# A change to a kernel

A Trainium2 kernel in raw Bass. Each change is traced through the code before it is run; then its result is given, and at the end why.

## The inputs

From the reference program:

~~~python
kernel_name = 'mk_audio_tower_d2_tok_audfeat256_r4_0c0dd4'
~~~

The reference program's inputs, by name, type and shape:

~~~text
x: float32 [64, 375, 16]
L0_tok_W: float32 [64, 256]
L0_tok_b: float32 [64]
L0_tok_gamma: float32 [64]
L0_tok_beta: float32 [64]
L0_attn_Wq: float32 [64, 64]
L0_attn_Wk: float32 [32, 64]
L0_attn_Wv: float32 [32, 64]
L0_attn_Wo: float32 [64, 64]
L0_ffn_gate_w: float32 [64, 8]
L0_ffn_gate_b: float32 [8]
L0_ffn_W1: float32 [8, 64, 128]
L0_ffn_b1: float32 [8, 128]
L0_ffn_W2: float32 [8, 128, 64]
L0_ffn_b2: float32 [8, 64]
L1_attn_x_mix: float32 [6, 64]
L1_attn_W_r: float32 [64, 64]
L1_attn_W_k: float32 [64, 64]
L1_attn_W_v: float32 [64, 64]
L1_attn_W_o: float32 [64, 64]
L1_attn_A_w: float32 [64, 64]
L1_attn_B_w: float32 [64, 64]
L1_attn_b_w: float32 [64]
L1_attn_A_a: float32 [64, 64]
L1_attn_B_a: float32 [64, 64]
L1_attn_b_a: float32 [64]
L1_attn_A_g: float32 [64, 128]
L1_attn_B_g: float32 [128, 64]
L1_attn_k_k: float32 [64]
L1_attn_k_a: float32 [64]
L1_attn_r_k: float32 [64]
L1_attn_gn_w: float32 [64]
L1_attn_gn_b: float32 [64]
L1_ffn_route_id: int32 [64]
L1_ffn_Wi: float32 [128, 64]
L1_ffn_bi: float32 [128]
L1_ffn_Wr: float32 [2, 16, 128, 128]
L1_ffn_br: float32 [2, 16, 128]
L1_ffn_Ws: float32 [2, 1, 128, 128]
L1_ffn_bs: float32 [2, 1, 128]
L1_ffn_Wo: float32 [64, 128]
L1_ffn_bo: float32 [64]
~~~

## The kernel

This version passes the check below. Parts that the changes do not touch are left out, as marked.

~~~python
import numpy as np
import concourse.bass as bass
from concourse import mybir
from contextlib import ExitStack
B, S_IN, F_IN = 64, 375, 16
PATCH, STRIDE, D = 16, 8, 64
T = (S_IN - PATCH) // STRIDE + 1
NH, NKV, HD = 8, 4, 8
E, HID = 8, 128
NR = 16
NL = 2
C = 4
PP = B // 2 // C
W = PP * T
LEVELS = (2, 4, 8, 16)
DECAY = -0.6065306597126334
SS_SCALE = 2.0 ** 20
NEG = -1.0e30
GROUPS = [
    [("tokA", 64), ("tokB", 64), ("mean", 128), ("vecs", 36)],
    [("wq", 128), ("wqr", 128), ("wk", 128), ("wkr", 128), ("wv", NKV * HD), ("cosq", T), ("sinq", T),
     ("cosk", T), ("sink", T), ("headmask", NH), ("identf", 128), ("identd", T), ("wo", 128)],
    [("gw", E), ("gb", E), ("tri", E * E), ("b1", E), ("w1", E * HID), ("w2", E * D), ("b2", 128)],
    [("Wr", 128), ("Wk", 128), ("Wvf", 128), ("Wvt", 64), ("Aw", 128), ("Bw", 128), ("Aa", 128), ("Ba", 128),
     ("Ag", 128), ("Bg", 64), ("Wo", 128), ("reset", W), ("mask4", 4 * T), ("maskL", T), ("negm1", T),
     ("negm1T", T), ("eye2", 2 * T), ("levels", len(LEVELS) * 2 * T), ("row32", 1)],
    [("Wi", 128), ("Ws", NL * 128), ("WoT", 64), ("Rb", NL * 128)],
]
COL, GROUP_OF, N_CONST = {}, {}, 0
GROUP_RANGE = []
# ... lines 31 to 36 left out
    GROUP_RANGE.append((_start, N_CONST))
VECS = ["tok_b", "gamma", "beta", "b_w", "b_a", "k_k", "k_a", "r_k", "gn_w", "gn_b", "bi", "bo",
        "eps_ln", "eps_gn", "zero", "ten_ln2", "mix0", "mix1", "mix2", "mix3", "mix4", "mix5", "eidx", "shared",
        "cw_mid", "cw_low", "rb_mid", "rb_low", "feat0", "feat1", "tok0", "tok1", "early0", "early1"]
H_, N_ = 0, W
def slot(i):
    return i * W
QBD_, KX_, VD_ = 5 * W, 8 * W, 16 * W
PB_ = VD_ + PP * 2 * NKV * 18
PT_ = PB_ + 512
XT_ = PT_ + 512
CH = T // 1 + 1
M4_, L_, TT_, U_, Y_ = slot(11), slot(9), slot(3), slot(19), slot(3)
KR_, X_, VT_, LT_, TB_, SA_ = ((slot(1), slot(17)), (slot(5), slot(7)), (slot(1), slot(17)), (slot(10), slot(15)),
                               (slot(5), slot(7)), (slot(5), slot(19)))
WG1_ = slot(19) + PP * D
ARENA = WG1_ + 2 * PP * 128
CW_ = slot(13) + 160
SEMS = """rb_steps r_steps g_steps cst0 cst1 cst2 cst3 cst4 cst_bf ids psum0 init oneka rb_split
r_id r_oh wsI
tok_mm tok_y h0 ln_mean ln_xc ln_sq ln_var ln_log ln_rs ln_out
q_mm q_mul q_sum q_bd k_mm k_mul k_sum kx v_mm vd s_mm s_max s_sub s_exp pt_mm pt_ev pv_mm o_rec att
attT_mm attT wo_mm h1
gate_mm g_sub g_exp g_cmp cw cwT_mm c_hi c_r c_mid cwT b2_mm b2_add
hid_mm gelu y_mm cwb y_mul acc
delta xi rk_mm rk vw_mm vw aw_mm aw_aa aw_sg ab_mm ab g_hid g_sig gg_mm gg cs ep em kk0 kk_sq kk_mm kk_cl kk_ln kk_rs
kk bt0 bt tk kp kt kr1 krr krb bon0 bon_mm bon vt_mm vt
m_mm m_ev lv1 tt1 ltb ttb lt32 sab x_mm x_ev t_mm t_ev u_mm u_ev y_mm2 y_ev z_mm z_ev w_mm sa o_mm o_ev
gn_a gn_b2 gn_g ro_mm h3 f_mm f_relu r_mm r_relu fo_mm fo out_done""".split()
LNS = ["lt", "l1", "l2", "l3", "gn", "l4"]
SEMS += [f"x{c}" for c in range(C)] + [f"wg{l}_{c}" for l in range(NL) for c in range(C)]
def norm_steps(k):
    return [("mean", k, 0.6), ("var", k, 0.6)]
STEPS = [("tok", 0, 1.3)] + norm_steps(0) + norm_steps(1) + [("q", 0, 1.2), ("k", 0, 1.2), ("v", 0, 1.6)]
for _i in range(PP):
    STEPS += [("s", _i, 0.8), ("t", _i, 0.4), ("pvb" if _i % 2 else "pva", _i, 0.3)]
STEPS += [("attT", 0, 0.8), ("wo", 0, 0.6)] + norm_steps(2) + [("gate", 0, 0.4), ("cwT", 0, 0.8), ("b2", 0, 0.6)]
for _i in range(E):
    STEPS += [("hid", _i, 1.2), ("y", _i, 0.8)]
STEPS += norm_steps(3) + [("rk", 0, 1.2), ("vw", 0, 1.2), ("aw", 0, 1.2), ("ab", 0, 0.6), ("gh", 0, 1.2), ("gg", 0, 0.6),
                          ("kk", 0, 0.6), ("bon", 0, 0.6), ("m", 0, 2.5), ("m", 1, 2.5),
                          ("vt", 0, 1.2)]
for _i in range(len(LEVELS)):
    STEPS += [("lx", _i, 1.3), ("lt", _i, 2.4)]
STEPS += [("u", 0, 1.8), ("y2", 0, 1.8), ("z", 0, 1.8), ("w", 0, 1.8), ("o", 0, 2.6)] + norm_steps(4)
STEPS += [("ro", 0, 0.6)] + norm_steps(5) + [("f", 0, 1.2), ("r", 0, 4.5), ("r", 1, 4.5), ("fo", 0, 0.6)]
def schedule():
    keyed, at = [], 0.0
    for n, (name, i, us) in enumerate(STEPS):
        for c in range(C):
            keyed.append((at + SKEW[c], n, c, name, i))
        at += us
    return [(name, i, c) for _, _, c, name, i in sorted(keyed)]
SKEW = (0.0, 0.0, 0.0, 0.0)
ORDER = schedule()
COUNT = {}
for _name, _i, _c in ORDER:
    COUNT[_name, _i, _c] = 1 + sum(1 for key in COUNT if key[0] == _name)
def audio_tower(nc, xT, consts, masks_bf, route, wr, out):
    fp32, bf16, i32 = mybir.dt.float32, mybir.dt.bfloat16, mybir.dt.int32
    ALU, ACT, AX = mybir.AluOpType, mybir.ActivationFunctionType, mybir.AxisListType
    ctx = ExitStack()
    with ctx:
        def sb(name, shape, dt):
            return ctx.enter_context(nc.sbuf_tensor(name, shape, dt))
        sem = {n: ctx.enter_context(nc.semaphore(n)) for n in SEMS}
        K = sb("K", [128, N_CONST], fp32)
        KB = sb("KB", [128, 128 + T + E * 128], bf16)
# ... lines 105 to 109 left out
        oneh = sb("oneh", [3 * (NR + 1), B], bf16)
        rb_split = sb("rb_split", [3 * (NR + 1), 2, NL * 128], bf16)
        smax = sb("smax", [128, C, NH], fp32)
        orec = sb("orec", [128, C, 2 * NH], fp32)
        oneka = sb("oneka", [128, 1], fp32)
        PS = ctx.enter_context(nc.psum_tensor("PS", [128, 2 * C, 512], fp32))
        def k(name, lo=0, hi=None, p0=0, p1=128):
            o, w = COL[name]
            return K[p0:p1, o + lo:o + (w if hi is None else hi)]
        def vec(name):
            o = COL["vecs"][0] + VECS.index(name)
            return K[:, o:o + 1]
        def a(c, off, n=W, p0=0, p1=128):
            return arena[p0:p1, c, off:off + n]
        def pair(ap, t=T):
            return ap.rearrange("q (p t) -> q p t", t=t)
        def bank(c, b, n=W, lo=0, p0=0, p1=128):
            return PS[p0:p1, 2 * c + b, lo:lo + n]
        def both(c, n=W):
            return PS[:, 2 * c:2 * c + 2, 0:n]
        def over_pairs(ap, n=PP):
            return ap.unsqueeze(1).broadcast_to([ap.shape[0], n, ap.shape[1]])
        def half(c, off, j, lo, n, rows=T):
            return arena[64 * j:64 * j + rows, c, off + lo:off + lo + n]
        def halves(ap):
            return ap.rearrange("q (b w) -> q b w", b=2)
        def to_bank(c, b, n, j, i, rows):
            return PS[64 * j:64 * j + rows, 2 * c + b, n * i:n * i + n]
        def m2(c):
            return a(c, M4_, 4 * W).rearrange("q (p u t) -> q p u t", u=4, t=T)[:, :, 2, :]
        def part_bf(c, i):
            return a(c, slot(i), W // 2).bitcast(bf16)
        rtmp = a(0, ARENA - 4 * B, 4 * B, 0, 1).rearrange("q (r b) -> q r b", b=B)
        identb, maskb, selb = KB[:, 0:128], KB[:, 128:128 + T], KB[:, 128 + T:]
        LN_EXP = "natural_log_exp_and_others"
        NORM_SLOTS = {p: (slot(2), slot(3)) for p in LNS}
# ... lines 146 to 148 left out
        def _(sp):
            def load_consts(g):
                lo, hi = GROUP_RANGE[g]
                sp.dma_start(K[:, lo:hi], consts[:, lo:hi]).then_inc(sem[f"cst{g}"], 16)
# ... lines 153 to 175 left out
            for c in range(C):
                sp.wait_ge(sem["fo"], c + 1)
                sp.dma_start(out[:, c * W:(c + 1) * W], a(c, slot(6))).then_inc(sem["out_done"], 16)
            sp.wait_ge(sem["out_done"], 16 * C)
        @block.gpsimd
        def _(pool):
            g = nc.gpsimd
            for c in range(C):
                g.memset(a(c, QBD_, 3 * W), 0.0)
                g.memset(a(c, VD_, PP * 2 * NKV * 18 + 512), 0.0).then_inc(sem["init"], 1)
            pool.wait_ge(sem["cst4"], 16)
            pool.wait_ge(sem["cst1"], 16)
            for l in range(NL):
                ws = k("Ws", 128 * l, 128 * l + 128)
                g.tensor_tensor(ws, ws, k("identf"), ALU.add).then_inc(sem["wsI"], 1)
            for name, i, c in ORDER:
                n = COUNT[name, i, c]
                if name == "q":
                    pool.wait_ge(sem["q_mul"], n)
                    g.tensor_tensor(a(c, slot(2)), a(c, slot(2)), a(c, slot(3)), ALU.add).then_inc(sem["q_sum"], 1)
                elif name == "k":
                    pool.wait_ge(sem["k_mul"], n)
# ... lines 198 to 210 left out
                    pool.wait_ge(sem["kk"], n)
# ... lines 212 to 234 left out
        def _(act):
            s = nc.scalar
            loaded = [None]
            def tables(name):
                if loaded[0] != name:
                    s.preload_act_table_set(name)
                    loaded[0] = name
            tables(LN_EXP)
            act.wait_ge(sem["cst0"], 16)
            for name, i, c in ORDER:
# ... lines 245 to 252 left out
                elif name == "var":
# ... lines 254 to 258 left out
                    act.wait_ge(sem["ln_log"], n)
                    s.activation(a(c, sq), a(c, sq), ACT.Exp, scale=-0.5).then_inc(sem["ln_rs"], 1)
                elif name == "q":
                    if c == 0:
                        act.wait_ge(sem["init"], C)
                    act.wait_ge(sem["q_sum"], n)
                    for j in range(2):
                        r0, r1 = 64 * j, 64 * j + 64
                        qb = a(c, QBD_, PP * 128, r0, r1).rearrange("q (p t) -> q p t", t=128)
                        last = s.copy(qb[:, :, 64 * j:64 * j + T], pair(a(c, slot(2), W, r0, r1)))
                    last.then_inc(sem["q_bd"], 1)
                elif name == "s":
                    pb = a(c, PB_, 512).rearrange("q (h t) -> q h t", t=64)[:, :, 0:T]
                    tables(LN_EXP)
                    act.wait_ge(sem["s_sub"], n)
                    s.activation(pb, pb, ACT.Exp).then_inc(sem["s_exp"], 1)
                elif name == "t":
                    act.wait_ge(sem["pt_mm"], n)
                    s.copy(a(c, PT_, 512).rearrange("q (r t) -> q r t", t=64)[:, :, 0:T],
                           bank(c, 1, 512).rearrange("q (r t) -> q r t", t=64)[:, :, 0:T]).then_inc(sem["pt_ev"], 1)
                elif name == "attT":
                    act.wait_ge(sem["attT_mm"], n)
                    s.copy(a(c, slot(4)), bank(c, 0)).then_inc(sem["attT"], 1)
                elif name == "gate":
                    tables(LN_EXP)
                    act.wait_ge(sem["g_sub"], n)
                    s.activation(a(c, slot(9), PP * E), a(c, slot(9), PP * E), ACT.Exp).then_inc(sem["g_exp"], 1)
                elif name == "cwT":
                    act.wait_ge(sem["cwT_mm"], n)
                    s.copy(part_bf(c, 10), bank(c, 1)).then_inc(sem["c_hi"], 1)
                    act.wait_ge(sem["c_r"], n)
                    s.copy(part_bf(c, 11), a(c, slot(5))).then_inc(sem["c_mid"], 1)
                elif name == "hid":
                    tables("gelu_and_others")
                    act.wait_ge(sem["hid_mm"], n)
                    s.activation(halves(a(c, slot(6), 2 * W)), both(c), ACT.Gelu,
                                 bias=k("b1", i, i + 1)).then_inc(sem["gelu"], 1)
                elif name == "y":
                    act.wait_ge(sem["y_mm"], n)
# ... lines 298 to 300 left out
                    s.copy(halves(a(c, slot(9), 2 * W)), both(c)).then_inc(sem["rk"], 1)
# ... lines 302 to 305 left out
                    s.activation(a(c, slot(12)), bank(c, 1), ACT.Tanh).then_inc(sem["vw"], 1)
# ... lines 307 to 322 left out
                    s.copy(a(c, slot(16)), bank(c, 0)).then_inc(sem["gg"], 1)
# ... lines 324 to 349 left out
                    last.then_inc(sem["vt"], 1)
# ... lines 351 to 371 left out
                    s.activation(a(c, SA_[0], 512), a(c, Y_, 512), ACT.Copy, scale=vec("tok0")).then_inc(sem["sab"], 1)
# ... lines 373 to 383 left out
        def _(dve):
# ... lines 385 to 390 left out
            def route_ids():
                rows = 3 * (NR + 1)
                dve.wait_ge(sem["ids"], 32)
                v.tensor_scalar(rtmp[:, 0, :], rid[:], 0.0, None, ALU.is_ge).then_inc(sem["r_steps"], 1)
                v.tensor_scalar(rtmp[:, 1, :], rid[:], float(NR - 1), None, ALU.is_le).then_inc(sem["r_steps"], 1)
                v.tensor_scalar(rtmp[:, 2, :], rid[:], float(-NR), None, ALU.add).then_inc(sem["r_steps"], 1)
                v.tensor_scalar(oneh[:], ridb[:], vec("eidx")[0:rows, :], vec("shared")[0:rows, :],
                                ALU.is_equal, ALU.max).then_inc(sem["r_oh"], 1)
                dve.wait_ge(sem["r_steps"], 2)
                v.tensor_tensor(rtmp[:, 3, :], rtmp[:, 0, :], rtmp[:, 1, :], ALU.mult).then_inc(sem["r_steps"], 1)
                dve.wait_ge(sem["r_steps"], 4)
                v.tensor_tensor(rtmp[:, 0, :], rtmp[:, 3, :], rtmp[:, 2, :], ALU.mult).then_inc(sem["r_steps"], 1)
                dve.wait_ge(sem["r_steps"], 5)
                v.tensor_scalar(ride[:], rtmp[:, 0, :], float(NR), None, ALU.add).then_inc(sem["r_id"], 1)
                dve.wait_ge(sem["cst4"], 16)
                rb = k("Rb", 0, NL * 128, 0, rows)
                hi, out_ = rb_split[:, 0, :], rb_split[:, 1, :]
                v.tensor_copy(hi, rb).then_inc(sem["rb_steps"], 1)
                dve.wait_ge(sem["rb_steps"], 1)
                v.scalar_tensor_tensor(out=rb, in0=hi, scalar=vec("rb_mid")[0:rows, :], in1=rb, op0=ALU.mult,
                                       op1=ALU.add).then_inc(sem["rb_steps"], 1)
                dve.wait_ge(sem["rb_steps"], 2)
                v.tensor_copy(hi, rb).then_inc(sem["rb_steps"], 1)
                dve.wait_ge(sem["rb_steps"], 3)
                v.scalar_tensor_tensor(out=out_, in0=hi, scalar=vec("rb_low")[0:rows, :], in1=rb, op0=ALU.mult,
                                       op1=ALU.add).then_inc(sem["rb_split"], 1)
            small = PP * E
            for name, i, c in ORDER:
# ... lines 419 to 455 left out
                elif name == "v":
                    if c == 0:
                        dve.wait_ge(sem["init"], C)
                    dve.wait_ge(sem["v_mm"], n)
                    for hh in range(2):
                        r0, r1 = 64 * hh, 64 * hh + 64
                        ones = a(c, VD_, PP * 2 * NKV * 18, r0, r1).rearrange("q (r u) -> q r u", u=18)
                        v.memset(ones[:, :, 9 * hh + 8:9 * hh + 9], 1.0)
                        for j in range(2):
                            vd = a(c, VD_, PP * 2 * NKV * 18, r0, r1).rearrange("q (p j g u) -> q p j g u", j=2, g=NKV,
                                                                                u=18)
                            last = v.tensor_copy(vd[:, :, j, :, 9 * hh:9 * hh + HD],
                                                 bank(c, j, PP * NKV * HD, 0, r0, r1).rearrange(
                                                     "q (p g d) -> q p g d", g=NKV, d=HD))
                    last.then_inc(sem["vd"], 1)
                    if c == 0:
                        route_ids()
                elif name == "s":
                    sc = bank(c, 0).rearrange("q (h t) -> q h t", t=T)
                    dve.wait_ge(sem["s_mm"], n)
                    v.tensor_reduce(smax[:, c, :], sc, AX.X, ALU.max).then_inc(sem["s_max"], 1)
                    dve.wait_ge(sem["s_max"], n)
                    v.tensor_tensor(a(c, PB_, 512).rearrange("q (h t) -> q h t", t=64)[:, :, 0:T], sc,
                                    smax[:, c, :].unsqueeze(2).broadcast_to([128, NH, T]),
                                    ALU.subtract).then_inc(sem["s_sub"], 1)
                elif name == "pvb":
                    o = bank(c, 0, 2 * NH * 9, W).rearrange("q (r u) -> q r u", u=9)
                    dve.wait_ge(sem["pv_mm"], n)
                    v.reciprocal(orec[:, c, :].unsqueeze(2), o[:, :, HD:HD + 1]).then_inc(sem["o_rec"], 1)
                    dve.wait_ge(sem["o_rec"], n)
                    v.tensor_tensor(a(c, slot(2) + (i - 1) * D, 2 * D).rearrange("q (r d) -> q r d", d=HD),
                                    o[:, :, 0:HD], orec[:, c, :].unsqueeze(2).broadcast_to([128, 2 * NH, HD]),
                                    ALU.mult).then_inc(sem["att"], 1)
                elif name == "wo":
                    dve.wait_ge(sem["wo_mm"], n)
                    v.tensor_tensor(a(c, H_), a(c, H_), bank(c, 1), ALU.add).then_inc(sem["h1"], 1)
                elif name == "gate":
                    if c == 0:
                        dve.wait_ge(sem["cst2"], 16)
                    lg = a(c, slot(9), small).rearrange("q (p e) -> q p e", e=E)
                    mx, sm = a(c, slot(9) + small, PP), a(c, slot(9) + 2 * small, PP)
                    cnt, cw = a(c, slot(9) + 3 * small, small), a(c, slot(9) + 4 * small, small)
                    gt, eq = a(c, slot(10), small * E), a(c, slot(12), small * E)
                    other = lg.unsqueeze(2).broadcast_to([128, PP, E, E])
                    self_ = lg.unsqueeze(3).broadcast_to([128, PP, E, E])
                    dve.wait_ge(sem["gate_mm"], n)
                    v.tensor_tensor(lg, bank(c, 0, small).rearrange("q (p e) -> q p e", e=E), over_pairs(k("gb")),
                                    ALU.add).then_inc(sem["g_steps"], 1)
                    dve.wait_ge(sem["g_steps"], 9 * (n - 1) + 1)
                    v.tensor_reduce(mx, lg, AX.X, ALU.max).then_inc(sem["g_steps"], 1)
                    dve.wait_ge(sem["g_steps"], 9 * (n - 1) + 2)
                    v.tensor_tensor(lg, lg, mx.unsqueeze(2).broadcast_to([128, PP, E]),
                                    ALU.subtract).then_inc(sem["g_sub"], 1)
                    dve.wait_ge(sem["g_exp"], n)
                    v.tensor_reduce(sm, lg, AX.X, ALU.add).then_inc(sem["g_steps"], 1)
                    dve.wait_ge(sem["g_steps"], 9 * (n - 1) + 3)
                    v.reciprocal(sm, sm).then_inc(sem["g_steps"], 1)
                    dve.wait_ge(sem["g_steps"], 9 * (n - 1) + 4)
                    v.tensor_tensor(lg, lg, sm.unsqueeze(2).broadcast_to([128, PP, E]), ALU.mult).then_inc(sem["g_steps"], 1)
                    dve.wait_ge(sem["g_steps"], 9 * (n - 1) + 5)
                    v.tensor_tensor(eq.rearrange("q (p e f) -> q p e f", e=E, f=E), other, self_,
                                    ALU.is_equal).then_inc(sem["g_cmp"], 1)
                    v.tensor_tensor(gt.rearrange("q (p e f) -> q p e f", e=E, f=E), other, self_,
                                    ALU.is_gt).then_inc(sem["g_cmp"], 1)
                    dve.wait_ge(sem["g_cmp"], 2 * n)
                    eqp = eq.rearrange("q (p r) -> q p r", r=E * E)
                    v.tensor_tensor(eqp, eqp, over_pairs(k("tri")), ALU.mult).then_inc(sem["g_steps"], 1)
                    dve.wait_ge(sem["g_steps"], 9 * (n - 1) + 6)
                    v.tensor_tensor(gt, gt, eq, ALU.add).then_inc(sem["g_steps"], 1)
                    dve.wait_ge(sem["g_steps"], 9 * (n - 1) + 7)
                    v.tensor_reduce(cnt, gt.rearrange("q (r f) -> q r f", f=E), AX.X, ALU.add).then_inc(sem["g_steps"], 1)
                    dve.wait_ge(sem["g_steps"], 9 * (n - 1) + 8)
                    v.scalar_tensor_tensor(out=cw, in0=cnt, scalar=2.0, in1=a(c, slot(9), small), op0=ALU.is_lt,
                                           op1=ALU.mult).then_inc(sem["g_steps"], 1)
                    dve.wait_ge(sem["g_steps"], 9 * n)
                    v.tensor_copy(a(c, CW_, 3 * small).rearrange("q (p r e) -> q p r e", r=3, e=E),
                                  cw.rearrange("q (p e) -> q p e", e=E).unsqueeze(2).broadcast_to(
                                      [128, PP, 3, E])).then_inc(sem["cw"], 1)
                elif name == "cwT":
                    dve.wait_ge(sem["c_hi"], n)
                    v.scalar_tensor_tensor(out=a(c, slot(5)), in0=part_bf(c, 10), scalar=vec("cw_mid"), in1=bank(c, 1),
                                           op0=ALU.mult, op1=ALU.add).then_inc(sem["c_r"], 1)
                    dve.wait_ge(sem["c_mid"], n)
                    v.scalar_tensor_tensor(out=part_bf(c, 12), in0=part_bf(c, 11), scalar=vec("cw_low"),
                                           in1=a(c, slot(5)), op0=ALU.mult, op1=ALU.add).then_inc(sem["cwT"], 1)
                elif name == "b2":
                    dve.wait_ge(sem["b2_mm"], n)
                    v.tensor_tensor(a(c, H_), a(c, H_), bank(c, 0), ALU.add).then_inc(sem["b2_add"], 1)
                elif name == "y":
                    dve.wait_ge(sem["cwb"], n)
                    if i >= 2:
                        dve.wait_ge(sem["acc"], COUNT["y", i - 2, c])
                    v.tensor_tensor(a(c, slot(3 + i % 2)), bank(c, 0), a(c, slot(8)), ALU.mult).then_inc(sem["y_mul"], 1)
                elif name == "rk":
# ... lines 550 to 552 left out
                    dve.wait_ge(sem["rk"], n)
# ... lines 554 to 573 left out
                    v.tensor_tensor(a(c, slot(3)), a(c, slot(3)), a(c, slot(4)), ALU.mult).then_inc(sem["kk"], 1)
                    dve.wait_ge(sem["kk"], n)
# ... lines 576 to 586 left out
                                           op0=ALU.mult, op1=ALU.mult).then_inc(sem["bon"], 1)
# ... lines 588 to 617 left out
                    v.tensor_scalar(a(c, SA_[1], 512), a(c, Y_, 512), vec("tok1"), None, ALU.mult).then_inc(sem["sa"], 1)
# ... lines 619 to 624 left out
                                           op1=ALU.add).then_inc(sem["fo"], 1)
        @block.tensor
        def _(pe):
            def mm(o, l, r, start=True, stop=True):
                return nc.tensor.matmul(o, l, r, start=start, stop=stop)
            def m4(c, p, u):
                return a(c, M4_ + (4 * p + u) * T, T)
            def tt(c, p, u):
                return a(c, TT_ + (2 * p + u) * T, T)
# ... lines 634 to 636 left out
            for name, i, c in ORDER:
# ... lines 638 to 650 left out
                    mm(bank(c, 0), k("mean"), a(c, src)).then_inc(sem["ln_mean"], 1)
                elif name == "var":
                    pe.wait_ge(sem["ln_sq"], COUNT["mean", i, c])
                    mm(bank(c, 1), k("mean"), a(c, NORM_SLOTS[LNS[i]][1])).then_inc(sem["ln_var"], 1)
# ... lines 655 to 671 left out
                elif name == "s":
                    if i == 0:
                        if c == 0:
                            pe.wait_ge(sem["cst_bf"], 16)
                        pe.wait_ge(sem["kx"], c + 1)
                        pe.wait_ge(sem["q_bd"], c + 1)
                        pe.wait_ge(sem["vd"], c + 1)
                    elif i % 2 == 0:
                        pe.wait_ge(sem["att"], COUNT["pvb", i - 1, c])
                    mm(bank(c, 0).rearrange("q (h t) -> q h t", t=T), identb,
                       maskb.unsqueeze(1).broadcast_to([128, NH, T]), stop=False)
                    mm(bank(c, 0), a(c, QBD_ + 128 * i, 128), a(c, KX_ + i * W), start=False).then_inc(sem["s_mm"], 1)
                elif name == "t":
                    pe.wait_ge(sem["s_exp"], n)
                    for g in range(NKV):
                        last = nc.tensor.transpose(bank(c, 1, 128, 128 * g), a(c, PB_ + 128 * g, 128), k("identf"))
                    last.then_inc(sem["pt_mm"], 1)
                elif name in ("pva", "pvb"):
                    pe.wait_ge(sem["pt_ev"], COUNT["t", i, c])
                    for g in range(NKV):
                        for j in range(2):
                            col = W + (i % 2) * NH * 9 + 18 * g
                            last = mm(PS[64 * j:64 * j + T, 2 * c, col:col + 18],
                                      a(c, PT_ + 128 * g + 64 * j, T, 0, 64 + T),
                                      a(c, VD_ + ((i * 2 + j) * NKV + g) * 18, 18, 0, 64 + T))
                    if name == "pvb":
                        last.then_inc(sem["pv_mm"], 1)
                elif name == "attT":
                    pe.wait_ge(sem["att"], COUNT["pvb", PP - 1, c])
                    for p, j in pairs:
                        last = mm(bank(c, 0, T, p * T, 64 * j, 64 * j + 64), half(c, slot(2), j, p * D, D),
                                  k("identd", 0, T, 64 * j, 64 * j + T))
                    last.then_inc(sem["attT_mm"], 1)
                elif name == "wo":
                    pe.wait_ge(sem["attT"], n)
                    mm(bank(c, 1), k("wo"), a(c, slot(4))).then_inc(sem["wo_mm"], 1)
                elif name == "gate":
                    if c == 0:
                        pe.wait_ge(sem["cst2"], 16)
                    pe.wait_ge(sem["ln_out"], COUNT["var", 2, c])
                    for p, j in pairs:
                        last = mm(to_bank(c, 0, E, j, p, T), half(c, N_, j, p * T, T, 64), k("gw", 0, E, 64 * j, 64 * j + 64))
                    last.then_inc(sem["gate_mm"], 1)
                elif name == "cwT":
                    pe.wait_ge(sem["cw"], n)
                    for p, j in pairs:
                        last = mm(to_bank(c, 1, T, j, p, 3 * E), half(c, CW_, j, 3 * p * E, 3 * E), k("identd", 0, T, 64 * j, 64 * j + T))
                    last.then_inc(sem["cwT_mm"], 1)
                elif name == "b2":
                    pe.wait_ge(sem["cwT"], n)
                    mm(bank(c, 0), k("b2"), a(c, slot(5))).then_inc(sem["b2_mm"], 1)
                elif name == "hid":
                    if i == 0:
                        pe.wait_ge(sem["b2_add"], c + 1)
                    else:
                        pe.wait_ge(sem["y_mul"], COUNT["y", i - 1, c])
                    for j in range(2):
                        last = mm(bank(c, j), k("w1", i * HID, i * HID + HID, 64 * j, 64 * j + 64), half(c, N_, j, 0, W, 64))
                    last.then_inc(sem["hid_mm"], 1)
                elif name == "y":
                    pe.wait_ge(sem["gelu"], n)
                    for j in range(2):
                        mm(bank(c, 0, W, 0, 64 * j, 64 * j + 64), k("w2", i * D, i * D + D), a(c, slot(6 + j)))
                    mm(bank(c, 1), selb[:, i * 128:i * 128 + 128], part_bf(c, 12)).then_inc(sem["y_mm"], 1)
# ... lines 736 to 741 left out
                elif name == "vw":
                    pe.wait_ge(sem["rk"], n)
                    mm(bank(c, 0), k("Wvf"), a(c, slot(6)))
                    mm(bank(c, 1), k("Aw"), a(c, slot(4))).then_inc(sem["vw_mm"], 1)
                elif name == "aw":
                    pe.wait_ge(sem["vw"], n)
# ... lines 748 to 753 left out
                    pe.wait_ge(sem["ab"], n)
# ... lines 755 to 765 left out
                    mm(bank(c, 1), k("mean"), a(c, slot(4))).then_inc(sem["kk_mm"], 1)
# ... lines 767 to 769 left out
                    mm(bank(c, 1), k("mean"), a(c, slot(8))).then_inc(sem["bon_mm"], 1)
# ... lines 771 to 773 left out
                            pe.wait_ge(sem[ready], COUNT["kk", 0, c])
# ... lines 775 to 796 left out
                        pe.wait_ge(sem["vt"], COUNT["vt", 0, c])
# ... lines 798 to 884 left out
def shape_constants():
# ... lines 886 to 890 left out
    cos = np.tile(np.cos(emb).T, (2 * NH, 1)).astype(np.float32)
    sin = np.tile(np.sin(emb).T, (2 * NH, 1)).astype(np.float32)
    sign = np.tile(np.where(np.arange(HD) < HD // 2, -1.0, 1.0), 2 * NH)[:, None].astype(np.float32)
# ... lines 894 to 899 left out
    t = np.arange(T)[None, :]
    z["identd"] = r == t
    z["mean"] = ((q[:, None] // 64) == (q[None, :] // 64)) / float(D)
    z["tri"] = np.tile((np.arange(E)[None, :] < np.arange(E)[:, None]).reshape(1, -1), (128, 1))
    z["reset"] = np.tile((np.arange(W) % T != 0)[None, :], (128, 1))
    z["mask4"] = np.concatenate([r < t, r <= t, r < t, -1.0 * (r <= t)], 1)
    z["maskL"] = (r > t) & (r < T)
# ... lines 907 to 920 left out
def kernel(**inputs):
# ... lines 922 to 927 left out
    def bd(m):
        o = np.zeros((128, 2 * m.shape[1]), np.float32)
        o[:64, :m.shape[1]] = m
        o[64:, m.shape[1]:] = m
        return o
    def dup(m):
        return np.concatenate([m, m], 0)
# ... lines 935 to 938 left out
    cst.update(
        tokA=wt[:, :128].T, tokB=wt[:, 128:].T, wq=bd(wq.T), wqr=bd(wq[rot].T), wk=bd(wk.T), wkr=bd(wk[rot].T),
        wv=dup(inp["L0_attn_Wv"].T), wo=bd(inp["L0_attn_Wo"].T), gw=dup(inp["L0_ffn_gate_w"]),
        gb=np.tile(inp["L0_ffn_gate_b"][None], (128, 1)), b1=inp["L0_ffn_b1"].T,
        w1=dup(inp["L0_ffn_W1"].transpose(1, 0, 2).reshape(D, -1)),
        w2=inp["L0_ffn_W2"].transpose(1, 0, 2).reshape(HID, -1),
# ... lines 945 to 949 left out
    b2 = np.zeros((128, 128), np.float32)
# ... lines 951 to 954 left out
        at = part * (NR + 1)
# ... lines 956 to 958 left out
    vecs = np.zeros((128, 36), np.float32)
# ... lines 960 to 970 left out
    row = np.arange(128)
# ... lines 972 to 977 left out
    for j in range(2):
        for n, rows in (("feat", D), ("tok", T), ("early", 32)):
            vecs[64 * j:64 * j + rows, VECS.index(f"{n}{j}")] = 1
    cst["vecs"] = vecs
    packed = np.zeros((128, N_CONST), np.float32)
    for n, (o, w) in COL.items():
        packed[:cst[n].shape[0], o:o + w] = cst[n]
# ... lines 985 to 993 left out
    args = [nc.dram_tensor(n, v.shape, _mybir.dt.from_np(v.dtype), kind="ExternalInput").ap() for n, v in arrays.items()]
    args.append(nc.dram_tensor("out", (128, C * W), _mybir.dt.float32, kind="ExternalOutput").ap())
# ... lines 996 to 1000 left out
~~~

## The check

Each version is built for the chip and then run in the instruction-level simulator with its race detector on. The run must end, and the outputs must be finite and agree with the reference within bounds. A version can fail by a data race, a semaphore race, a deadlock, NaN or inf, wrong values, a read of memory that it has not written, or a refusal by the build. The simulator fills memory that was never written with NaN and refuses most reads of bytes that still belong to an earlier tile.

## Change 1, to the kernel above

~~~diff
--- before.py
+++ after.py
@@ -20,7 +20,7 @@
     [("tokA", 64), ("tokB", 64), ("mean", 128), ("vecs", 36)],
     [("wq", 128), ("wqr", 128), ("wk", 128), ("wkr", 128), ("wv", NKV * HD), ("cosq", T), ("sinq", T),
      ("cosk", T), ("sink", T), ("headmask", NH), ("identf", 128), ("identd", T), ("wo", 128)],
-    [("gw", E), ("gb", E), ("tri", E * E), ("b1", E), ("w1", E * HID), ("w2", E * D), ("b2", 128)],
+    [("gw", E), ("gb", E), ("desc", E), ("b1", E), ("w1", E * HID), ("w2", E * D), ("b2", 128)],
     [("Wr", 128), ("Wk", 128), ("Wvf", 128), ("Wvt", 64), ("Aw", 128), ("Bw", 128), ("Aa", 128), ("Ba", 128),
      ("Ag", 128), ("Bg", 64), ("Wo", 128), ("reset", W), ("mask4", 4 * T), ("maskL", T), ("negm1", T),
      ("negm1T", T), ("eye2", 2 * T), ("levels", len(LEVELS) * 2 * T), ("row32", 1)],
@@ -57,7 +57,7 @@
 tok_mm tok_y h0 ln_mean ln_xc ln_sq ln_var ln_log ln_rs ln_out
 q_mm q_mul q_sum q_bd k_mm k_mul k_sum kx v_mm vd s_mm s_max s_sub s_exp pt_mm pt_ev pv_mm o_rec att
 attT_mm attT wo_mm h1
-gate_mm g_sub g_exp g_cmp cw cwT_mm c_hi c_r c_mid cwT b2_mm b2_add
+gate_mm g_sub g_exp cw cwT_mm c_hi c_r c_mid cwT b2_mm b2_add
 hid_mm gelu y_mm cwb y_mul acc
 delta xi rk_mm rk vw_mm vw aw_mm aw_aa aw_sg ab_mm ab g_hid g_sig gg_mm gg cs ep em kk0 kk_sq kk_mm kk_cl kk_ln kk_rs
 kk bt0 bt tk kp kt kr1 krr krb bon0 bon_mm bon vt_mm vt
@@ -65,29 +65,43 @@
 gn_a gn_b2 gn_g ro_mm h3 f_mm f_relu r_mm r_relu fo_mm fo out_done""".split()
 LNS = ["lt", "l1", "l2", "l3", "gn", "l4"]
 SEMS += [f"x{c}" for c in range(C)] + [f"wg{l}_{c}" for l in range(NL) for c in range(C)]
-def norm_steps(k):
-    return [("mean", k, 0.6), ("var", k, 0.6)]
-STEPS = [("tok", 0, 1.3)] + norm_steps(0) + norm_steps(1) + [("q", 0, 1.2), ("k", 0, 1.2), ("v", 0, 1.6)]
-for _i in range(PP):
-    STEPS += [("s", _i, 0.8), ("t", _i, 0.4), ("pvb" if _i % 2 else "pva", _i, 0.3)]
-STEPS += [("attT", 0, 0.8), ("wo", 0, 0.6)] + norm_steps(2) + [("gate", 0, 0.4), ("cwT", 0, 0.8), ("b2", 0, 0.6)]
-for _i in range(E):
-    STEPS += [("hid", _i, 1.2), ("y", _i, 0.8)]
-STEPS += norm_steps(3) + [("rk", 0, 1.2), ("vw", 0, 1.2), ("aw", 0, 1.2), ("ab", 0, 0.6), ("gh", 0, 1.2), ("gg", 0, 0.6),
-                          ("kk", 0, 0.6), ("bon", 0, 0.6), ("m", 0, 2.5), ("m", 1, 2.5),
-                          ("vt", 0, 1.2)]
-for _i in range(len(LEVELS)):
-    STEPS += [("lx", _i, 1.3), ("lt", _i, 2.4)]
-STEPS += [("u", 0, 1.8), ("y2", 0, 1.8), ("z", 0, 1.8), ("w", 0, 1.8), ("o", 0, 2.6)] + norm_steps(4)
-STEPS += [("ro", 0, 0.6)] + norm_steps(5) + [("f", 0, 1.2), ("r", 0, 4.5), ("r", 1, 4.5), ("fo", 0, 0.6)]
 def schedule():
-    keyed, at = [], 0.0
-    for n, (name, i, us) in enumerate(STEPS):
+    order = []
+    def stage(*steps):
+        for name, i in steps:
+            order.extend((name, i, c) for c in range(C))
+    def norm(k):
+        stage(("mean", k), ("var", k))
+    stage(("tok", 0))
+    norm(0)
+    norm(1)
+    stage(("q", 0), ("k", 0), ("v", 0), ("s", 0), ("e", 0))
+    for i in range(PP):
         for c in range(C):
-            keyed.append((at + SKEW[c], n, c, name, i))
-        at += us
-    return [(name, i, c) for _, _, c, name, i in sorted(keyed)]
-SKEW = (0.0, 0.0, 0.0, 0.0)
+            order.append(("t", i, c))
+            if i < PP - 1:
+                order.append(("s", i + 1, c))
+            order.append(("pv", i, c))
+            if i < PP - 1:
+                order.append(("e", i + 1, c))
+    stage(("attT", 0), ("wo", 0))
+    norm(2)
+    stage(("gate", 0))
+    order.append(("top2", 0, 0))
+    stage(("cwT", 0), ("cw2", 0), ("b2", 0))
+    for i in range(E):
+        stage(("hid", i), ("y", i))
+    norm(3)
+    stage(("rk", 0), ("vw", 0), ("aw", 0), ("ab", 0), ("gh", 0), ("gg", 0), ("kk", 0), ("bon", 0), ("m", 0), ("m", 1),
+          ("vt", 0))
+    for i in range(len(LEVELS)):
+        stage(("lx", i), ("lt", i))
+    stage(("u", 0), ("y2", 0), ("z", 0), ("w", 0), ("o", 0))
+    norm(4)
+    stage(("ro", 0))
+    norm(5)
+    stage(("f", 0), ("r", 0), ("r", 1), ("fo", 0))
+    return order
 ORDER = schedule()
 COUNT = {}
 for _name, _i, _c in ORDER:
@@ -110,7 +124,7 @@
         oneh = sb("oneh", [3 * (NR + 1), B], bf16)
         rb_split = sb("rb_split", [3 * (NR + 1), 2, NL * 128], bf16)
         smax = sb("smax", [128, C, NH], fp32)
-        orec = sb("orec", [128, C, 2 * NH], fp32)
+        orec = sb("orec", [128, C, NH], fp32)
         oneka = sb("oneka", [128, 1], fp32)
         PS = ctx.enter_context(nc.psum_tensor("PS", [128, 2 * C, 512], fp32))
         def k(name, lo=0, hi=None, p0=0, p1=128):
@@ -137,6 +151,8 @@
             return PS[64 * j:64 * j + rows, 2 * c + b, n * i:n * i + n]
         def m2(c):
             return a(c, M4_, 4 * W).rearrange("q (p u t) -> q p u t", u=4, t=T)[:, :, 2, :]
+        def gate(r, n=C * PP * E):
+            return a(0, slot(14) + C * PP * E * r, n)
         def part_bf(c, i):
             return a(c, slot(i), W // 2).bitcast(bf16)
         rtmp = a(0, ARENA - 4 * B, 4 * B, 0, 1).rearrange("q (r b) -> q r b", b=B)
@@ -267,10 +283,10 @@
                         qb = a(c, QBD_, PP * 128, r0, r1).rearrange("q (p t) -> q p t", t=128)
                         last = s.copy(qb[:, :, 64 * j:64 * j + T], pair(a(c, slot(2), W, r0, r1)))
                     last.then_inc(sem["q_bd"], 1)
-                elif name == "s":
+                elif name == "e":
                     pb = a(c, PB_, 512).rearrange("q (h t) -> q h t", t=64)[:, :, 0:T]
                     tables(LN_EXP)
-                    act.wait_ge(sem["s_sub"], n)
+                    act.wait_ge(sem["s_sub"], COUNT["s", i, c])
                     s.activation(pb, pb, ACT.Exp).then_inc(sem["s_exp"], 1)
                 elif name == "t":
                     act.wait_ge(sem["pt_mm"], n)
@@ -279,13 +295,14 @@
                 elif name == "attT":
                     act.wait_ge(sem["attT_mm"], n)
                     s.copy(a(c, slot(4)), bank(c, 0)).then_inc(sem["attT"], 1)
-                elif name == "gate":
+                elif name == "top2":
                     tables(LN_EXP)
                     act.wait_ge(sem["g_sub"], n)
-                    s.activation(a(c, slot(9), PP * E), a(c, slot(9), PP * E), ACT.Exp).then_inc(sem["g_exp"], 1)
+                    s.activation(gate(0), gate(0), ACT.Exp).then_inc(sem["g_exp"], 1)
                 elif name == "cwT":
                     act.wait_ge(sem["cwT_mm"], n)
                     s.copy(part_bf(c, 10), bank(c, 1)).then_inc(sem["c_hi"], 1)
+                elif name == "cw2":
                     act.wait_ge(sem["c_r"], n)
                     s.copy(part_bf(c, 11), a(c, slot(5))).then_inc(sem["c_mid"], 1)
                 elif name == "hid":
@@ -478,63 +495,66 @@
                     v.tensor_tensor(a(c, PB_, 512).rearrange("q (h t) -> q h t", t=64)[:, :, 0:T], sc,
                                     smax[:, c, :].unsqueeze(2).broadcast_to([128, NH, T]),
                                     ALU.subtract).then_inc(sem["s_sub"], 1)
-                elif name == "pvb":
-                    o = bank(c, 0, 2 * NH * 9, W).rearrange("q (r u) -> q r u", u=9)
+                elif name == "pv":
+                    o = bank(c, 1, 512).rearrange("q (g u) -> q g u", g=NKV)[:, :, T:T + 18].rearrange(
+                        "q g (h u) -> q g h u", u=HD + 1)
+                    rec = orec[:, c, :].rearrange("q (g h) -> q g h", h=2).unsqueeze(3)
                     dve.wait_ge(sem["pv_mm"], n)
-                    v.reciprocal(orec[:, c, :].unsqueeze(2), o[:, :, HD:HD + 1]).then_inc(sem["o_rec"], 1)
+                    v.reciprocal(rec, o[:, :, :, HD:HD + 1]).then_inc(sem["o_rec"], 1)
                     dve.wait_ge(sem["o_rec"], n)
-                    v.tensor_tensor(a(c, slot(2) + (i - 1) * D, 2 * D).rearrange("q (r d) -> q r d", d=HD),
-                                    o[:, :, 0:HD], orec[:, c, :].unsqueeze(2).broadcast_to([128, 2 * NH, HD]),
-                                    ALU.mult).then_inc(sem["att"], 1)
+                    v.tensor_tensor(a(c, slot(2) + i * D, D).rearrange("q (g h d) -> q g h d", h=2, d=HD),
+                                    o[:, :, :, 0:HD], rec.broadcast_to([128, NKV, 2, HD]), ALU.mult).then_inc(sem["att"], 1)
                 elif name == "wo":
                     dve.wait_ge(sem["wo_mm"], n)
                     v.tensor_tensor(a(c, H_), a(c, H_), bank(c, 1), ALU.add).then_inc(sem["h1"], 1)
-                elif name == "gate":
-                    if c == 0:
-                        dve.wait_ge(sem["cst2"], 16)
-                    lg = a(c, slot(9), small).rearrange("q (p e) -> q p e", e=E)
-                    mx, sm = a(c, slot(9) + small, PP), a(c, slot(9) + 2 * small, PP)
-                    cnt, cw = a(c, slot(9) + 3 * small, small), a(c, slot(9) + 4 * small, small)
-                    gt, eq = a(c, slot(10), small * E), a(c, slot(12), small * E)
-                    other = lg.unsqueeze(2).broadcast_to([128, PP, E, E])
-                    self_ = lg.unsqueeze(3).broadcast_to([128, PP, E, E])
-                    dve.wait_ge(sem["gate_mm"], n)
-                    v.tensor_tensor(lg, bank(c, 0, small).rearrange("q (p e) -> q p e", e=E), over_pairs(k("gb")),
-                                    ALU.add).then_inc(sem["g_steps"], 1)
-                    dve.wait_ge(sem["g_steps"], 9 * (n - 1) + 1)
-                    v.tensor_reduce(mx, lg, AX.X, ALU.max).then_inc(sem["g_steps"], 1)
-                    dve.wait_ge(sem["g_steps"], 9 * (n - 1) + 2)
-                    v.tensor_tensor(lg, lg, mx.unsqueeze(2).broadcast_to([128, PP, E]),
-                                    ALU.subtract).then_inc(sem["g_sub"], 1)
-                    dve.wait_ge(sem["g_exp"], n)
-                    v.tensor_reduce(sm, lg, AX.X, ALU.add).then_inc(sem["g_steps"], 1)
-                    dve.wait_ge(sem["g_steps"], 9 * (n - 1) + 3)
-                    v.reciprocal(sm, sm).then_inc(sem["g_steps"], 1)
-                    dve.wait_ge(sem["g_steps"], 9 * (n - 1) + 4)
-                    v.tensor_tensor(lg, lg, sm.unsqueeze(2).broadcast_to([128, PP, E]), ALU.mult).then_inc(sem["g_steps"], 1)
-                    dve.wait_ge(sem["g_steps"], 9 * (n - 1) + 5)
-                    v.tensor_tensor(eq.rearrange("q (p e f) -> q p e f", e=E, f=E), other, self_,
-                                    ALU.is_equal).then_inc(sem["g_cmp"], 1)
-                    v.tensor_tensor(gt.rearrange("q (p e f) -> q p e f", e=E, f=E), other, self_,
-                                    ALU.is_gt).then_inc(sem["g_cmp"], 1)
-                    dve.wait_ge(sem["g_cmp"], 2 * n)
-                    eqp = eq.rearrange("q (p r) -> q p r", r=E * E)
-                    v.tensor_tensor(eqp, eqp, over_pairs(k("tri")), ALU.mult).then_inc(sem["g_steps"], 1)
-                    dve.wait_ge(sem["g_steps"], 9 * (n - 1) + 6)
-                    v.tensor_tensor(gt, gt, eq, ALU.add).then_inc(sem["g_steps"], 1)
-                    dve.wait_ge(sem["g_steps"], 9 * (n - 1) + 7)
-                    v.tensor_reduce(cnt, gt.rearrange("q (r f) -> q r f", f=E), AX.X, ALU.add).then_inc(sem["g_steps"], 1)
-                    dve.wait_ge(sem["g_steps"], 9 * (n - 1) + 8)
-                    v.scalar_tensor_tensor(out=cw, in0=cnt, scalar=2.0, in1=a(c, slot(9), small), op0=ALU.is_lt,
-                                           op1=ALU.mult).then_inc(sem["g_steps"], 1)
-                    dve.wait_ge(sem["g_steps"], 9 * n)
-                    v.tensor_copy(a(c, CW_, 3 * small).rearrange("q (p r e) -> q p r e", r=3, e=E),
-                                  cw.rearrange("q (p e) -> q p e", e=E).unsqueeze(2).broadcast_to(
-                                      [128, PP, 3, E])).then_inc(sem["cw"], 1)
+                elif name == "top2":
+                    dve.wait_ge(sem["cst2"], 16)
+                    dve.wait_ge(sem["gate_mm"], C)
+                    steps = [0]
+                    def step(instruction):
+                        steps[0] += 1
+                        instruction.then_inc(sem["g_steps"], 1)
+                        dve.wait_ge(sem["g_steps"], steps[0])
+                    def rows(r):
+                        return gate(r).rearrange("q (r e) -> q r e", e=E)
+                    def chunks(ap):
+                        return ap.rearrange("q (c p e) -> q c p e", c=C, e=E)
+                    def wide(ap):
+                        return ap.unsqueeze(2).broadcast_to([128, C * PP, E])
+                    prob, equal, first, rest = rows(0), rows(1), rows(2), rows(3)
+                    top = gate(4, C * PP)
+                    desc = k("desc").unsqueeze(1).broadcast_to([128, C * PP, E])
+                    logits = PS.rearrange("q (c b) n -> q c b n", b=2)[:, :, 0, 0:small].rearrange(
+                        "q c (p e) -> q c p e", e=E)
+                    step(v.tensor_tensor(chunks(gate(0)), logits,
+                                         k("gb").unsqueeze(1).unsqueeze(1).broadcast_to([128, C, PP, E]), ALU.add))
+                    step(v.tensor_reduce(top, prob, AX.X, ALU.max))
+                    v.tensor_tensor(prob, prob, wide(top), ALU.subtract).then_inc(sem["g_sub"], 1)
+                    dve.wait_ge(sem["g_exp"], 1)
+                    step(v.tensor_reduce(top, prob, AX.X, ALU.add))
+                    step(v.reciprocal(top, top))
+                    step(v.tensor_tensor(prob, prob, wide(top), ALU.mult))
+                    for source, taken in ((prob, first), (rest, equal)):
+                        step(v.tensor_reduce(top, source, AX.X, ALU.max))
+                        step(v.tensor_tensor(equal, source, wide(top), ALU.is_equal))
+                        step(v.tensor_tensor(equal, equal, desc, ALU.mult))
+                        step(v.tensor_reduce(top, equal, AX.X, ALU.max))
+                        step(v.tensor_tensor(taken, equal, wide(top), ALU.is_equal))
+                        if taken is first:
+                            step(v.scalar_tensor_tensor(out=rest, in0=first, scalar=-2.0, in1=prob, op0=ALU.mult,
+                                                        op1=ALU.add))
+                    step(v.tensor_tensor(equal, equal, first, ALU.add))
+                    for cc in range(C):
+                        def thrice(r):
+                            return gate(r)[:, cc * small:(cc + 1) * small].rearrange(
+                                "q (p e) -> q p e", e=E).unsqueeze(2).broadcast_to([128, PP, 3, E])
+                        v.tensor_tensor(a(cc, CW_, 3 * small).rearrange("q (p r e) -> q p r e", r=3, e=E), thrice(1),
+                                        thrice(0), ALU.mult).then_inc(sem["cw"], 1)
                 elif name == "cwT":
                     dve.wait_ge(sem["c_hi"], n)
                     v.scalar_tensor_tensor(out=a(c, slot(5)), in0=part_bf(c, 10), scalar=vec("cw_mid"), in1=bank(c, 1),
                                            op0=ALU.mult, op1=ALU.add).then_inc(sem["c_r"], 1)
+                elif name == "cw2":
                     dve.wait_ge(sem["c_mid"], n)
                     v.scalar_tensor_tensor(out=part_bf(c, 12), in0=part_bf(c, 11), scalar=vec("cw_low"),
                                            in1=a(c, slot(5)), op0=ALU.mult, op1=ALU.add).then_inc(sem["cwT"], 1)
@@ -676,28 +696,28 @@
                         pe.wait_ge(sem["kx"], c + 1)
                         pe.wait_ge(sem["q_bd"], c + 1)
                         pe.wait_ge(sem["vd"], c + 1)
-                    elif i % 2 == 0:
-                        pe.wait_ge(sem["att"], COUNT["pvb", i - 1, c])
+                    else:
+                        pe.wait_ge(sem["s_sub"], COUNT["s", i - 1, c])
                     mm(bank(c, 0).rearrange("q (h t) -> q h t", t=T), identb,
                        maskb.unsqueeze(1).broadcast_to([128, NH, T]), stop=False)
                     mm(bank(c, 0), a(c, QBD_ + 128 * i, 128), a(c, KX_ + i * W), start=False).then_inc(sem["s_mm"], 1)
                 elif name == "t":
-                    pe.wait_ge(sem["s_exp"], n)
+                    pe.wait_ge(sem["s_exp"], COUNT["e", i, c])
+                    if i:
+                        pe.wait_ge(sem["att"], COUNT["pv", i - 1, c])
                     for g in range(NKV):
                         last = nc.tensor.transpose(bank(c, 1, 128, 128 * g), a(c, PB_ + 128 * g, 128), k("identf"))
                     last.then_inc(sem["pt_mm"], 1)
-                elif name in ("pva", "pvb"):
+                elif name == "pv":
                     pe.wait_ge(sem["pt_ev"], COUNT["t", i, c])
                     for g in range(NKV):
                         for j in range(2):
-                            col = W + (i % 2) * NH * 9 + 18 * g
-                            last = mm(PS[64 * j:64 * j + T, 2 * c, col:col + 18],
+                            last = mm(bank(c, 1, 18, 128 * g + T, 64 * j, 64 * j + T),
                                       a(c, PT_ + 128 * g + 64 * j, T, 0, 64 + T),
                                       a(c, VD_ + ((i * 2 + j) * NKV + g) * 18, 18, 0, 64 + T))
-                    if name == "pvb":
-                        last.then_inc(sem["pv_mm"], 1)
+                    last.then_inc(sem["pv_mm"], 1)
                 elif name == "attT":
-                    pe.wait_ge(sem["att"], COUNT["pvb", PP - 1, c])
+                    pe.wait_ge(sem["att"], COUNT["pv", PP - 1, c])
                     for p, j in pairs:
                         last = mm(bank(c, 0, T, p * T, 64 * j, 64 * j + 64), half(c, slot(2), j, p * D, D),
                                   k("identd", 0, T, 64 * j, 64 * j + T))
@@ -718,7 +738,7 @@
                         last = mm(to_bank(c, 1, T, j, p, 3 * E), half(c, CW_, j, 3 * p * E, 3 * E), k("identd", 0, T, 64 * j, 64 * j + T))
                     last.then_inc(sem["cwT_mm"], 1)
                 elif name == "b2":
-                    pe.wait_ge(sem["cwT"], n)
+                    pe.wait_ge(sem["c_r"], n)
                     mm(bank(c, 0), k("b2"), a(c, slot(5))).then_inc(sem["b2_mm"], 1)
                 elif name == "hid":
                     if i == 0:
@@ -729,6 +749,8 @@
                         last = mm(bank(c, j), k("w1", i * HID, i * HID + HID, 64 * j, 64 * j + 64), half(c, N_, j, 0, W, 64))
                     last.then_inc(sem["hid_mm"], 1)
                 elif name == "y":
+                    if i == 0:
+                        pe.wait_ge(sem["cwT"], n)
                     pe.wait_ge(sem["gelu"], n)
                     for j in range(2):
                         mm(bank(c, 0, W, 0, 64 * j, 64 * j + 64), k("w2", i * D, i * D + D), a(c, slot(6 + j)))
@@ -900,7 +922,7 @@
     t = np.arange(T)[None, :]
     z["identd"] = r == t
     z["mean"] = ((q[:, None] // 64) == (q[None, :] // 64)) / float(D)
-    z["tri"] = np.tile((np.arange(E)[None, :] < np.arange(E)[:, None]).reshape(1, -1), (128, 1))
+    z["desc"] = np.tile(float(E) - np.arange(E)[None, :], (128, 1))
     z["reset"] = np.tile((np.arange(W) % T != 0)[None, :], (128, 1))
     z["mask4"] = np.concatenate([r < t, r <= t, r < t, -1.0 * (r <= t)], 1)
     z["maskL"] = (r > t) & (r < T)
~~~

### Trace

1. Hunks in order.
- Constants: `tri` (64 columns) becomes `desc` (8 columns), in group 2.
- `SEMS` drops `g_cmp`.
- `STEPS`/`SKEW` give way to an explicit `schedule()` with new names `e`, `pv`, `top2`, `cw2`.
- `orec` shrinks to `[128, C, NH]`.
- `gate(r)` is added in chunk 0 at `slot(14)`.
- ACT: `s`→`e`, `gate`→`top2`, `cwT` split.
- DVE: `pv` per pair from bank 1, one `top2` for all chunks, `cwT` split.
- PE: `s` waits `s_sub`, `t` waits `e` and `att`, `pv` writes bank 1, `b2` waits `c_r`, `y` waits `cwT`.
- Host: `z["desc"]`.

2. Numbers. T = 45, PP = 8, C = 4, W = 360, small = 64. Order per (i, c): t(i), s(i+1), pv(i), e(i+1). s(0) and e(0) for all chunks come first. COUNT s(0,c) = c+1, s(1,c) = 5+c and s(7,c) = 29+c; e and pv count alike in their own order.

3. Can the queues block? PE t(0,0) needs `s_exp` 1, which ACT e(0,0) gives after `s_sub` 1. PE s(1,0) needs `s_sub` 1, already given. PE pv(0,0) needs `pt_ev` 1 from ACT t(0,0), which precedes e(1,0) on ACT. DVE runs s(1,0) before pv(0,0), and PE issues s(1,0) first too. Middle trip, t(4,0): `s_exp` 17, `att` COUNT pv(3,0) = 13, both from earlier groups. Last: t(7,3) needs `s_exp` 32 and `att` 28; there is no s(8). `attT` waits `att` 29+c. No cycle.

4. Is bank 0 safe when s(i+1) overlaps the rest of trip i? `pe.wait_ge(sem["s_sub"], COUNT["s", i - 1, c])` follows both the reduce (`s_max`) and the subtract that read bank 0. PV no longer lives there. Closed by that wait.

5. May DVE s(i+1) overwrite PB while the transposes of t(i) read it? It waits `s_mm` of s(i+1), issued after those transposes. The Trainium skill's TensorE page says matmuls complete in program order, and a transpose is a matmul, so `s_mm` covers them. ACT's exp for i finished before t(i) began.

6. Bank 1: t(i) writes 512 columns, ACT copies columns 0:45 of every 64 and increments `pt_ev`, then PE writes `128 * g + T`, columns 45..62 of each 128. These stay inside the bank and outside what was copied. DVE reads after `pv_mm`; t(i+1) waits `att` for pv(i). PT is rewritten by ACT only after `pt_mm`(i+1), behind pv(i) on PE. For i = 0, earlier users of bank 1 are covered by s(0)'s `vd`, `kx`, `q_bd` waits. Each PV matmul starts its own group on distinct columns, so clearing bits costs no sum.

7. Layout: `[:, :, T:T + 18]` split to `h u` with u = 9 gives [128,4,2,9]; `rec` is [128,4,2,1]. Destination `slot(2) + i * D` with (g h d) is head 2g+h, as before. It ends at 720+512 = 1232, below QBD at 1800. Reuse of `orec`: the reciprocal of pv(i) waits `pv_mm`(i), which lies behind PE's wait on `att`(i-1), so the old reader is done.

8. Which bytes are in the padding rows of that read? PB columns 45..63 of each 64 come only from the memset to 0.0 (`PP * 2 * NKV * 18 + 512` covers PB). The transpose therefore puts 0 in PSUM partitions 45..63 and 109..127, and PV writes only 45 partitions per half. The reciprocal there is 1/0, and the product 0 times inf, landing in slot 2 on padding partitions. Does anything consume them? `half(c, slot(2), j, p * D, D)` takes rows 64j..64j+44 only, so `attT` is clean. Later norm steps use slot 2 as scratch and write it first, as far as printed.

9. Would the intermediate itself be rejected? The earlier read of bank 0 columns 360..503 in the same partitions had no printed writer. The version passes, so those bytes come from an initialisation in lines left out, for which a semaphore `psum0` exists. Its value is not printed. If it is zero, as the name hints, the earlier code made the same inf. This stays a real open risk, though it cannot reach the output.

10. `gate` region: slot 14 = 5040, rows of 256, r = 0..3 up to 6064, `top` to 6096. This overlaps chunk 0's KX and VD. `dve.wait_ge(sem["gate_mm"], C)` is behind all attention matmuls on the in-order PE. CW is 4840..5032, below 5040, so writing chunk 0's CW while gate(0) and gate(1) are still read is disjoint.

11. Logits: bank 0 of all four chunks in one read, three free dims, all after `gate_mm` 4. Padding partitions hold the finite output of the full 128-row `mean` matmul. PE writes bank 0 again only at `b2`, behind `cw`. The Trainium skill allows one instruction to read several PSUM banks. The other operand is SBUF, so there is only one PSUM input.

12. Selection by hand: probabilities .4, .4, .2. `equal` = 1,1,0; times desc 8,7,6 gives 8,7,0; max 8; `first` = 1,0,0. `rest` = -1.6,.4,.2. The second pass gives `equal` = 0,7,0, then 0,1,0. The sum is 1,1,0: the same tie rule as the lower-index count. `step` waits after every increment, so each RAW is closed; `g_sub` then `g_exp` enclose the exp. `g_steps` has no other printed user now.

13. `cw`: four increments, PE `cwT` waits c+1. The broadcast [128,8,3,8] matches the destination. ACT `cwT` and `cw2` count c+1 each. `b2` reads slot 5 after `c_r`, its only printed writer here; `c_mid` and `cw2` only read it. Bank 1's readers, `c_hi` and `c_r`, are finished before `b2_add` lets `hid` write both banks.

14. `part_bf(c, 12)` is read by `y`; `if i == 0: pe.wait_ge(sem["cwT"], n)` with n = c+1 closes it, and later i follow in order.

15. Left-out lines (SP's loads into WG1, some handlers) may hold waits or names touched by the new order; nothing printed shows a clash. `desc` is (128, 8), fitting its width of 8.

16. Weighing: no race, cycle or value fault was found. The riskiest new access is DVE's whole-partition reciprocal of bank 1. `attT` reading only 45 rows per half keeps its padding out of the results. The remaining doubt is whether non-finite padding alone is refused. The forecast is a pass, with E as the alternative.

Verdict before the run: it passes the check (chance of passing: 69 in 100).

### Result

The version produced NaN or inf.

~~~text
NonfiniteError: orec has 2432 nonfinite elements, 29.6875%
~~~

## Trying a fix

Step 8 found this fault: `orec` takes 1/0 on the padding partitions. The message's 29.6875% is 38 of 128 partitions, the 19 of each half; its 2432 is 38 times 64, though a row of `orec` holds 32. A repair must keep the reciprocal and its product on rows `0:T` and `64:64 + T`.

~~~diff
--- before.py
+++ after.py
@@ -497,12 +497,19 @@
                                     ALU.subtract).then_inc(sem["s_sub"], 1)
                 elif name == "pv":
-                    o = bank(c, 1, 512).rearrange("q (g u) -> q g u", g=NKV)[:, :, T:T + 18].rearrange(
-                        "q g (h u) -> q g h u", u=HD + 1)
-                    rec = orec[:, c, :].rearrange("q (g h) -> q g h", h=2).unsqueeze(3)
+                    views = []
+                    for r0 in (0, 64):
+                        o = bank(c, 1, 512, 0, r0, r0 + T).rearrange("q (g u) -> q g u", g=NKV)[:, :, T:T + 18].rearrange(
+                            "q g (h u) -> q g h u", u=HD + 1)
+                        rec = orec[r0:r0 + T, c, :].rearrange("q (g h) -> q g h", h=2).unsqueeze(3)
+                        views.append((r0, o, rec))
                     dve.wait_ge(sem["pv_mm"], n)
-                    v.reciprocal(rec, o[:, :, :, HD:HD + 1]).then_inc(sem["o_rec"], 1)
-                    dve.wait_ge(sem["o_rec"], n)
-                    v.tensor_tensor(a(c, slot(2) + i * D, D).rearrange("q (g h d) -> q g h d", h=2, d=HD),
-                                    o[:, :, :, 0:HD], rec.broadcast_to([128, NKV, 2, HD]), ALU.mult).then_inc(sem["att"], 1)
+                    for r0, o, rec in views:
+                        v.reciprocal(rec, o[:, :, :, HD:HD + 1]).then_inc(sem["o_rec"], 1)
+                    dve.wait_ge(sem["o_rec"], 2 * n)
+                    for r0, o, rec in views:
+                        last = v.tensor_tensor(
+                            a(c, slot(2) + i * D, D, r0, r0 + T).rearrange("q (g h d) -> q g h d", h=2, d=HD),
+                            o[:, :, :, 0:HD], rec.broadcast_to([T, NKV, 2, HD]), ALU.mult)
+                    last.then_inc(sem["att"], 1)
                 elif name == "wo":
                     dve.wait_ge(sem["wo_mm"], n)
~~~

Both instructions now touch only rows that PV wrote, whose denominators are sums of exponentials, and `attT` reads exactly those rows. `o_rec` rises twice per pair, so its wait becomes `2 * n`; `att` still rises once, on the second product, as `vd` does. The padding rows of slot 2 keep their older values, likely finite. Remaining risks are a left-out user of `o_rec`, or of unwritten `orec` rows, and a fault in `top2` that the stop hid. A pass is more likely. Chance of passing: 82 in 100.

The patched version passed the check.

The pass confirms that the non-finite values came from the padding partitions; it leaves the doubling of the count unexplained, and the patched version was not run on a chip. The patch cures the fault and keeps the change. It gives up one reciprocal and one product for all 128 partitions. "A repair must keep" overstates: a non-zero padding divisor would also do.

## Why change 1 failed

The deciding rule is the stated check, which lists "NaN or inf" as a failure; the message shows that it reaches an intermediate. Before the change the sums lay in bank 0, columns 360..503, where no printed transpose writes; their padding kept contents set in unprinted lines, evidently with a finite reciprocal. On a chip, not run, the printed code suggests no harm: `attT` reads only 45 rows per half through `half(c, slot(2), ...)`.

The trace in hindsight. Step 8 derived the fault: "The reciprocal there is 1/0". It then asked only whether a later instruction consumes the result. Step 9 raised the right question and leaned on an assumption: "If it is zero, as the name hints, the earlier code made the same inf". The first version's pass argues against that, since the check reaches `orec` and would have met the same inf there. The move was visible: the divisor went from bank 0 past `W`, untouched by transposes, to bank 1, which `nc.tensor.transpose(bank(c, 1, 128, 128 * g), ...)` fills with PB's zeros on every trip. That holds on every schedule, so step 16, which calls this reciprocal the riskiest access and yet says that no value fault was found, should have counted it as a fault and forecast NaN or inf. Step 6 is also loose, without effect on the result: it puts each PV matmul "on distinct columns", but the two matmuls of one `g` share their 18 columns and are kept apart by their partitions, which lie in different quadrants.

To carry over. When a full-partition reciprocal is moved to another PSUM region, work out what the padding partitions hold there. Under a check that counts non-finite intermediates, a zero divisor can be a failure even if its result cannot reach the output.
